# A change to a kernel

A Trainium2 kernel in Tile for eight cores. Each change is traced through the code before it is run; then its result is given, and at the end why.

## The inputs

From the reference program:

~~~python
kernel_name = 'mk_macaron_d1_jaxref_r4_16d556'
_drawn_inputs = setup_float32
def setup_float32(seed: int=0):
    np.random.seed(seed)
    _w = jnp.asarray
    def _L0_attn_setup():
        import jax, jax.numpy as jnp
        import numpy as np
        import math
        B, T, D, H = (2, 512, 256, 16)
        DH = D // H
        def rotate_half(x):
            x1 = x[..., ::2]
            x2 = x[..., 1::2]
            return jnp.stack((-x2, x1), axis=-1).reshape(x.shape)
        key = jax.random.key(0)
        k1, k2, k3 = jax.random.split(key, 3)
        x = jax.random.normal(k1, (B, T, D), dtype=jnp.float32)
        Wqkv = jax.random.normal(k2, (3 * D, D), dtype=jnp.float32) * (1.0 / math.sqrt(D))
        Wo = jax.random.normal(k3, (D, D), dtype=jnp.float32) * (1.0 / math.sqrt(D))
        return {'x': x, 'Wqkv': Wqkv, 'Wo': Wo}
    _L0_attn_in = _L0_attn_setup()
    def _L0_ffn_setup():
        import jax, jax.numpy as jnp
        import numpy as np
        TOP_K = 2
        key = jax.random.key(0)
        ks = jax.random.split(key, 6)
        B, S, D, E = (8, 1024, 256, 8)
        s = 1.0 / np.sqrt(D)
        return {'x': jax.random.normal(ks[0], (B, S, D), dtype=jnp.float32), 'Wr': jax.random.normal(ks[1], (D, E), dtype=jnp.float32) * s, 'br': jnp.zeros((E,), dtype=jnp.float32), 'W1': jax.random.normal(ks[2], (E, D, D), dtype=jnp.float32) * s, 'b1': jnp.zeros((E, D), dtype=jnp.float32), 'W2': jax.random.normal(ks[3], (E, D, D), dtype=jnp.float32) * s, 'b2': jnp.zeros((E, D), dtype=jnp.float32)}
    _L0_ffn_in = _L0_ffn_setup()
    _d = {'L0_attn_x': _L0_attn_in['x'], 'L0_attn_Wqkv': _L0_attn_in['Wqkv'], 'L0_attn_Wo': _L0_attn_in['Wo'], 'L0_ffn_Wr': _L0_ffn_in['Wr'], 'L0_ffn_br': _L0_ffn_in['br'], 'L0_ffn_W1': _L0_ffn_in['W1'], 'L0_ffn_b1': _L0_ffn_in['b1'], 'L0_ffn_W2': _L0_ffn_in['W2'], 'L0_ffn_b2': _L0_ffn_in['b2']}
    _x0 = _d['L0_attn_x']
    _d['L0_attn_x'] = jax.random.normal(jax.random.fold_in(jax.random.key(0), 1), (32, 512, 256), dtype=_x0.dtype)
    del _x0
    return _d
def setup_float32(seed=0):
    import zlib
    import numpy as np
    out = dict(_drawn_inputs(seed))
    spreads = {'L0_ffn_br': (0.0, 0.1), 'L0_ffn_b1': (0.0, 0.1), 'L0_ffn_b2': (0.0, 0.1)}
    factors = {}
    for name, (base, spread) in spreads.items():
        noise = np.random.default_rng([zlib.crc32(name.encode()), seed]).standard_normal(out[name].shape)
        drawn = base * np.exp(spread * noise) if base else spread * noise
        out[name] = jnp.asarray(drawn.astype(out[name].dtype))
    for name, factor in factors.items():
        out[name] = (out[name] * factor).astype(out[name].dtype)
    return out
def setup_inputs():
    return {k: jnp.asarray(v).astype(jnp.bfloat16) for k, v in setup_float32(0).items()}
~~~

## The kernel

This version passes the check below.

~~~python
import itertools
import math
import numpy as np
from concourse import bass, bass_isa, mybir
from concourse.libnrt import PhysicalAddress, get_dma_mask_from_physical, logical_to_physical_core_id
BF = mybir.dt.bfloat16
F32 = mybir.dt.float32
U32 = mybir.dt.uint32
ALU = mybir.AluOpType
ACTF = mybir.ActivationFunctionType
ENG = mybir.EngineType
NB = 4
EPS = 1e-5
SAFE = 1e30
def input_shard_spec():
    return {"L0_attn_x": (("core_a", "core_b", "hbm"), None, None)}
def kernel(tc, ins, outs):
    nc = tc.nc
    out = outs[0]
    x = ins["L0_attn_x"]
    Wqkv, Wo = ins["L0_attn_Wqkv"], ins["L0_attn_Wo"]
    Wr, br = ins["L0_ffn_Wr"], ins["L0_ffn_br"]
    W1, b1, W2, b2 = ins["L0_ffn_W1"], ins["L0_ffn_b1"], ins["L0_ffn_W2"], ins["L0_ffn_b2"]
    import ml_dtypes
    pos = np.arange(512, dtype=np.float64)
    freqs = np.exp(-math.log(10000.0) * np.arange(0, 16, 2) / 16.0)
    rowf = freqs[(np.arange(128) % 16) // 2]
    ang = rowf[:, None] * pos[None, :]
    sign = np.where(np.arange(128) % 2 == 0, -1.0, 1.0)[:, None]
    cs = np.concatenate([np.cos(ang), np.sin(ang) * sign], axis=1).astype(ml_dtypes.bfloat16)
    cs_d = nc.inline_tensor(cs, name="rope_cs")
    ident_d = nc.inline_tensor(np.eye(128).astype(ml_dtypes.bfloat16), name="ident_bf16")
    par = ((np.arange(128) % 32) // 16)[:, None]
    hm_d = nc.inline_tensor(np.concatenate([par == 0, par == 1], axis=1).astype(np.float32), name="head_mask")
    iota_d = nc.inline_tensor(np.tile(np.arange(8, dtype=np.float32), (4, 1)), name="iota8")
    from contextlib import ExitStack
    with ExitStack() as es:
        pool = lambda name, bufs, **kw: es.enter_context(tc.sbuf_pool(name=name, bufs=bufs, **kw))
        cst = pool("cst", 1)
        PIECES = [(0, 0, 4), (1, 0, 4), (2, 0, 4), (3, 0, 2), (3, 2, 2)]
        land = [
            nc.dram_tensor(f"land{i}", (7, n * 128, 256), BF, kind="Internal") for i, (_, _, n) in enumerate(PIECES)
        ]
        lands = [l[:, :, :] for l in land]
        cc = es.enter_context(tc.collective(replica_groups=[list(range(8))], shared_outs=lands, sems=len(PIECES)))
        work = pool("work", 2)
        small = pool("small", 4)
        epool = pool("ep", 16)
        ps = es.enter_context(tc.psum_pool(name="ps", bufs=1))
        def mm_ps(shape, dt, name):
            return ps.tile(shape, dt, name=name, tag="aux", bufs=2)
        x0r = cst.tile([4, 256], BF, name="x0r")
        nc.sync.dma_start(out=x0r[:], in_=x[:, 0, :])
        ident = cst.tile([128, 128], BF, name="ident")
        nc.scalar.dma_start(out=ident[:], in_=ident_d[:, :])
        wr_sb = cst.tile([128, 2, 8], BF, name="wr_sb")
        nc.scalar.dma_start(out=wr_sb[:], in_=Wr[:, :].rearrange("(k p) e -> p k e", p=128))
        br_sb = cst.tile([4, 8], BF, name="br_sb")
        nc.gpsimd.dma_start(out=br_sb[:], in_=br[None, :].to_broadcast([4, 8]))
        iota8 = cst.tile([4, 8], F32, name="iota8")
        nc.gpsimd.dma_start(out=iota8[:], in_=iota_d[:, :])
        xs = []
        for b in range(NB):
            t = cst.tile([128, 4, 256], BF, name=f"x{b}")
            nc.sync.dma_start(out=t[:], in_=x[b, :, :].rearrange("(t p) d -> p t d", p=128))
            xs.append(t)
        b1_sb = cst.tile([8, 256], BF, name="b1_sb")
        nc.gpsimd.dma_start(out=b1_sb[:], in_=b1[:, :])
        hm_sb = cst.tile([128, 2], F32, name="hm_sb")
        nc.gpsimd.dma_start(out=hm_sb[:], in_=hm_d[:, :])
        wqkv_r = cst.tile([128, 6, 256], BF, name="wqkv_r")
        nc.scalar.dma_start(out=wqkv_r[:], in_=Wqkv[:, :].rearrange("(m p) d -> p m d", p=128))
        wo_r = cst.tile([128, 2, 256], BF, name="wo_r")
        nc.scalar.dma_start(out=wo_r[:], in_=Wo[:, :].rearrange("(m p) d -> p m d", p=128))
        cs_sb = cst.tile([128, 2, 512], BF, name="cs_sb")
        nc.scalar.dma_start(out=cs_sb[:], in_=cs_d[:, :].rearrange("p (c t) -> p c t", c=2))
        euler = cst.tile([128, 1], F32, name="euler")
        nc.vector.memset(euler[:], math.e)
        ones1 = cst.tile([128, 1], F32, name="ones1")
        nc.vector.memset(ones1[:], 1.0)
        onesf = cst.tile([128, 128], F32, name="onesf")
        nc.vector.memset(onesf[:], 1.0 / 256.0)
        b2_sb = cst.tile([128, 256], BF, name="b2_sb")
        nc.vector.memset(b2_sb[:], 0.0)
        nc.gpsimd.dma_start(out=b2_sb[0:8, :], in_=b2[:, :])
        ohbs = []
        for i in range(2):
            t = cst.tile([128, 4, 128], BF, name=f"ohb{i}")
            nc.vector.memset(t[:], 0.0)
            ohbs.append(t)
        mhalf = cst.tile([128, 4], F32, name="mhalf")
        nc.vector.memset(mhalf[:], -0.5)
        warm = cst.tile([128, 4], F32, name="warm")
        nc.scalar.activation(out=warm[:], in_=mhalf[:], func=ACTF.Gelu)
        VS = []
        for i in range(NB):
            t = cst.tile([128, 4, 16, 17], BF, name=f"vs{i}")
            nc.vector.memset(t[:, :, :, 16:17], 1.0)
            VS.append(t)
        def rstd_of(var, n):
            ve = small.tile([128, n], F32, name="ve")
            nc.vector.tensor_scalar(out=ve[:], in0=var, scalar1=EPS, scalar2=None, op0=ALU.add)
            r = small.tile([128, n], F32, name="rs")
            nc.gpsimd.tensor_tensor(out=r[:], in0=ve[:], in1=mhalf[:, 0:n], op=ALU.pow)
            return r
        def split_hl(src, shape, name):
            hl = small.tile([128, 2] + shape, BF, name=name)
            nc.vector.tensor_copy(out=hl[:, 0], in_=src)
            nc.vector.tensor_tensor(out=hl[:, 1], in0=src, in1=hl[:, 0], op=ALU.subtract)
            return hl
        def ln_fm_pre(xf):
            cat = small.tile([128, 2, 8], F32, name="cat")
            nc.vector.tensor_copy(out=cat[:, :, 0:4], in_=xf[:])
            nc.vector.tensor_tensor(out=cat[:, :, 4:8], in0=xf[:], in1=xf[:], op=ALU.mult)
            return cat
        def ln_fm_a(xf, cat):
            p = mm_ps([128, 8], F32, "t0p")
            for k in range(2):
                nc.tensor.matmul(p[:], lhsT=onesf[:], rhs=cat[:, k, :], start=k == 0, stop=k == 1)
            mq = small.tile([128, 8], F32, name="mq")
            nc.vector.tensor_copy(out=mq[:], in_=p[:])
            var = small.tile([128, 4], F32, name="var")
            nc.vector.tensor_tensor(out=var[:], in0=mq[:, 0:4], in1=mq[:, 0:4], op=ALU.mult)
            nc.vector.tensor_tensor(out=var[:], in0=mq[:, 4:8], in1=var[:], op=ALU.subtract)
            nc.vector.tensor_scalar(out=var[:], in0=var[:], scalar1=0.0, scalar2=EPS, op0=ALU.max, op1=ALU.add)
            r = small.tile([128, 4], F32, name="rs")
            nc.gpsimd.tensor_tensor(out=r[:], in0=var[:], in1=mhalf[:, 0:4], op=ALU.pow)
            xn = small.tile([128, 2, 4], F32, name="xn0")
            nc.vector.tensor_tensor(
                out=xn[:], in0=xf[:], in1=mq[:, 0:4].unsqueeze(1).to_broadcast([128, 2, 4]), op=ALU.subtract
            )
            return xn, r
        def ln_fm_b(xn, r):
            nc.vector.tensor_tensor(
                out=xn[:], in0=xn[:], in1=r[:].unsqueeze(1).to_broadcast([128, 2, 4]), op=ALU.mult
            )
            return split_hl(xn[:], [2, 4], "xnhl")
        def route_logits(hl, tag):
            p = mm_ps([4, 8], F32, "lgp")
            i = 0
            for k in range(2):
                for q in range(2):
                    nc.tensor.matmul(p[:], lhsT=hl[:, q, k, :], rhs=wr_sb[:, k, :], start=i == 0, stop=i == 3)
                    i += 1
            lg = small.tile([4, 8], F32, name="lg")
            nc.vector.tensor_tensor(out=lg[:], in0=p[:], in1=br_sb[:], op=ALU.add)
            m8 = small.tile([4, 8], F32, name="m8")
            nc.vector.max(out=m8[:], in_=lg[:])
            idx = cst.tile([4, 8], U32, name=f"idx{tag}")
            nc.vector.max_index(out=idx[:], in_max=m8[:], in_values=lg[:])
            return idx
        def fetch(idx, b, w1t, w2t):
            for e in range(2):
                w1t[b, e] = wexp.tile([128, 2, 256], BF, name=f"w1_{b}{e}")
                w2t[b, e] = wexp.tile([128, 2, 256], BF, name=f"w2_{b}{e}")
            ei = [nc.sync.value_load(idx[b : b + 1, e : e + 1], min_val=0, max_val=7) for e in range(2)]
            for src, dst in ((W1, w1t), (W2, w2t)):
                for e in range(2):
                    nc.sync.dma_start(
                        out=dst[b, e][:],
                        in_=src[bass.ds(ei[e], 1), :, :].rearrange("o (k p) f -> p (o k) f", p=128),
                    )
        def onehot(idx):
            idf = small.tile([4, 8], F32, name="idf")
            nc.vector.tensor_copy(out=idf[:], in_=idx[:])
            oh = small.tile([4, 2, 8], BF, name="oh")
            for e in range(2):
                nc.vector.tensor_scalar(
                    out=oh[:, e, :], in0=iota8[:], scalar1=idf[:, e : e + 1], scalar2=None, op0=ALU.is_equal
                )
            return oh
        def onehot_T(oh):
            pt = mm_ps([8, 2, 4], BF, "ohp")
            for e in range(2):
                nc.tensor.transpose(pt[:, e, :], oh[:, e, :], ident[0:4, 0:4])
            ohT = small.tile([8, 2, 4], BF, name="ohT")
            nc.vector.tensor_copy(out=ohT[:], in_=pt[:])
            return ohT
        def bias_select(ohT, tag):
            pb = mm_ps([128, 2, 2, 4], F32, "b1p")
            for ec in range(2):
                nc.tensor.matmul(
                    pb[:, ec], lhsT=b1_sb[:, ec * 128 : ec * 128 + 128], rhs=ohT[:], start=True, stop=True
                )
            b1s = cst.tile([128, 2, 2, 4], F32, name=f"b1s{tag}")
            nc.vector.tensor_copy(out=b1s[:], in_=pb[:])
            ohs = small.tile([8, 4], F32, name="ohs")
            nc.vector.tensor_tensor(out=ohs[:], in0=ohT[:, 0, :], in1=ohT[:, 1, :], op=ALU.add)
            nc.vector.tensor_copy(out=ohbs[tag][0:8], in_=ohs[:].unsqueeze(2).to_broadcast([8, 4, 128]))
            return b1s, ohbs[tag]
        wexp = pool("wexp", 1)
        def ln_sums(src, ts):
            n = len(ts)
            st = small.tile([128, n, 6], F32, name="st")
            mv = small.tile([128, n, 2], F32, name="mv")
            for i, t in enumerate(ts):
                nc.vector.bn_stats(out=st[:, i, :], in_=src[:, t, :])
            for i in range(n):
                nc.vector.bn_aggr(out=mv[:, i, :], in_=st[:, i, :])
            return mv, rstd_of(mv[:, :, 1], n)
        def ln_scale(src, ts, mv, r, act=False, xn=None):
            n = len(ts)
            if xn is None:
                xn = work.tile([128, n, 256], BF, name="xn", bufs=3)
            if act:
                nb = small.tile([128, n], F32, name="nb")
                nc.vector.scalar_tensor_tensor(
                    out=nb[:], in0=mv[:, :, 0], scalar=-1.0, in1=r[:], op0=ALU.mult, op1=ALU.mult
                )
            for i, t in enumerate(ts):
                if act:
                    nc.scalar.activation(
                        out=xn[:, i, :], in_=src[:, t, :], func=ACTF.Identity, bias=nb[:, i : i + 1],
                        scale=r[:, i : i + 1],
                    )
                else:
                    nc.vector.tensor_scalar(
                        out=xn[:, i, :], in0=src[:, t, :], scalar1=mv[:, i, 0:1], scalar2=r[:, i : i + 1],
                        op0=ALU.subtract, op1=ALU.mult,
                    )
            return xn
        def ln_stats(src, ts, xn=None):
            return ln_scale(src, ts, *ln_sums(src, ts), xn=xn)
        evac = lambda: tc.high_priority(offset=400)
        def copy(act, out, in_):
            if act:
                nc.scalar.copy(out=out, in_=in_)
            else:
                nc.vector.tensor_copy(out=out, in_=in_)
        def to_T(xn, n, name, act=False, xT=None):
            p = mm_ps([128, 2, n * 128], BF, "tp")
            for t in range(n):
                for k in range(2):
                    nc.tensor.transpose(
                        p[:, k, t * 128 : t * 128 + 128], xn[:, t, k * 128 : k * 128 + 128], ident[:]
                    )
            if xT is None:
                xT = work.tile([128, 2, n * 128], BF, name=name)
            with evac():
                copy(act, xT[:], p[:])
            return xT
        def ffn_h(b, xT, n, r, hT, e):
            p = ps.tile([128, 2, 512], F32, name="sc", tag="sc", bufs=3)
            for ec in range(2):
                for k in range(2):
                    nc.tensor.matmul(
                        p[:, ec, 0 : n * 128], lhsT=r[0][b, e][:, k, ec * 128 : ec * 128 + 128], rhs=xT[:, k, :],
                        start=k == 0, stop=k == 1,
                    )
            for ec in range(2):
                nc.scalar.activation(
                    out=hT[:, e * 2 + ec, :], in_=p[:, ec, 0 : n * 128], func=ACTF.Gelu,
                    bias=r[2][:, ec, e, b : b + 1],
                )
        def ffn_o(b, hT, src, dst, ts, tp, r):
            p = mm_ps([128, 2, 256], F32, "fo")
            for tt in range(2):
                t = tp * 2 + tt
                nc.tensor.matmul(p[:, tt, :], lhsT=r[3][:, b, :], rhs=b2_sb[:], start=True, stop=False)
                for e in range(2):
                    for ec in range(2):
                        nc.tensor.matmul(
                            p[:, tt, :], lhsT=hT[:, e * 2 + ec, t * 128 : t * 128 + 128],
                            rhs=r[1][b, e][:, ec, :], start=False, stop=e == 1 and ec == 1,
                        )
            d0 = ts[0] + tp * 2
            with evac():
                nc.vector.scalar_tensor_tensor(
                    out=dst[:, d0 : d0 + 2, :], in0=p[:], scalar=0.25, in1=src[:, tp * 2 : tp * 2 + 2, :],
                    op0=ALU.mult, op1=ALU.add,
                )
        t0 = {}
        def token0_hidden():
            w1t, w2t, b1s = r1[0], r1[1], r1[2]
            p = mm_ps([128, 4, 2, 2], F32, "h0p")
            for b in range(NB):
                for e in range(2):
                    for ec in range(2):
                        i = 0
                        for k in range(2):
                            for q in range(2):
                                nc.tensor.matmul(
                                    p[:, b, e, ec : ec + 1], lhsT=w1t[b, e][:, k, ec * 128 : ec * 128 + 128],
                                    rhs=hl1[:, q, k, b : b + 1], start=i == 0, stop=i == 3,
                                )
                                i += 1
            h0 = small.tile([128, 4, 2, 2], F32, name="h0")
            nc.vector.tensor_tensor(out=h0[:], in0=p[:], in1=b1s[:].rearrange("p c e b -> p b e c"), op=ALU.add)
            g0 = small.tile([128, 16], F32, name="g0")
            nc.scalar.activation(out=g0[:], in_=h0[:].rearrange("p b e c -> p (b e c)"), func=ACTF.Gelu)
            t0["ghl"] = split_hl(g0[:], [16], "ghl")
        def proj_fm(w, off, hl, name):
            p = mm_ps([128, 2, 4], F32, name)
            for vt in range(2):
                i = 0
                for k in range(2):
                    for q in range(2):
                        nc.tensor.matmul(
                            p[:, vt, :], lhsT=w[:, k, off + vt * 128 : off + 128 + vt * 128], rhs=hl[:, q, k, :],
                            start=i == 0, stop=i == 3,
                        )
                        i += 1
            return p
        def token0_gen():
            p = mm_ps([128, 2, 4], F32, "o0p")
            w2t, ohb, ghl = r1[1], r1[3], t0["ghl"]
            o0 = small.tile([128, 2, 4], F32, name="o0")
            for fc in range(2):
                for b in range(NB):
                    o = p[:, fc, b : b + 1]
                    nc.tensor.matmul(
                        o, lhsT=b2_sb[:, fc * 128 : fc * 128 + 128], rhs=ohb[:, b, 0:1], start=True, stop=False
                    )
                    for e in range(2):
                        for ec in range(2):
                            for q in range(2):
                                c = b * 4 + e * 2 + ec
                                nc.tensor.matmul(
                                    o, lhsT=w2t[b, e][:, ec, fc * 128 : fc * 128 + 128], rhs=ghl[:, q, c : c + 1],
                                    start=False, stop=e == 1 and ec == 1 and q == 1,
                                )
                nc.vector.tensor_copy(out=o0[:, fc, :], in_=p[:, fc, :])
                if fc == 0:
                    yield
            x01 = small.tile([128, 2, 4], F32, name="x01")
            nc.vector.scalar_tensor_tensor(
                out=x01[:], in0=o0[:], scalar=0.25, in1=x0f[:], op0=ALU.mult, op1=ALU.add
            )
            cat = ln_fm_pre(x01)
            yield
            hl = ln_fm_b(*ln_fm_a(x01, cat))
            yield
            p = proj_fm(wT, 512, hl, "v0p")
            v0 = small.tile([128, 2, 4], F32, name="v0")
            nc.vector.tensor_copy(out=v0[:], in_=p[:])
            vhl = split_hl(v0[:], [2, 4], "vhl")
            yield
            p = proj_fm(woT, 0, vhl, "w0p")
            x02 = small.tile([128, 2, 4], F32, name="x02")
            nc.vector.tensor_tensor(out=x02[:], in0=p[:], in1=x01[:], op=ALU.add)
            cat = ln_fm_pre(x02)
            yield
            hl2 = ln_fm_b(*ln_fm_a(x02, cat))
            yield
            t0["idx"] = route_logits(hl2, 1)
            oh = onehot(t0["idx"])
            yield
            ohT = onehot_T(oh)
            yield
            t0["r2"] = ({}, {}) + bias_select(ohT, 1)
            yield
        def qkv_gen(b, state):
            xn = ln_stats(x1s[b], range(4))
            vs = VS[b]
            yield
            xT = to_T(xn, 4, "xTq", b == 0)
            yield
            for i in (1, 0):
                raw = work.tile([128, 2, 512], BF, name="raw")
                for m in range(2):
                    p = mm_ps([128, 512], F32, "qk")
                    for k in range(2):
                        c = i * 256 + m * 128
                        nc.tensor.matmul(
                            p[:], lhsT=wT[:, k, c : c + 128], rhs=xT[:, k, :], start=k == 0, stop=k == 1
                        )
                    with evac():
                        copy(b == 0, raw[:, m, :], p[:])
                    if m == 0:
                        yield
                swp = work.tile([128, 2, 512], BF, name="swp")
                nc.sync.dma_start(out=swp[0:128:2], in_=raw[1:128:2])
                nc.sync.dma_start(out=swp[1:128:2], in_=raw[0:128:2])
                t1 = work.tile([128, 2, 512], BF, name="t1", bufs=1)
                nc.vector.tensor_tensor(
                    out=t1[:], in0=raw[:], in1=cs_sb[:, 0:1, :].to_broadcast([128, 2, 512]), op=ALU.mult
                )
                t2 = work.tile([128, 2, 512], BF, name="t2", bufs=1)
                (nc.gpsimd if b else nc.vector).tensor_tensor(
                    out=t2[:], in0=swp[:], in1=cs_sb[:, 1:2, :].to_broadcast([128, 2, 512]), op=ALU.mult
                )
                rot = work.tile([128, 2, 512], BF, name=("qT", "kT")[i], bufs=(4, 2)[i])
                nc.vector.tensor_tensor(out=rot[:], in0=t1[:], in1=t2[:], op=ALU.add)
                if i == 0:
                    state["q"] = rot
                else:
                    state["k"] = []
                    for par in range(2):
                        kp = work.tile([128, 2, 512], BF, name=f"k{par}", bufs=4)
                        nc.vector.tensor_scalar(
                            out=kp[:], in0=rot[:], scalar1=hm_sb[:, par : par + 1], scalar2=None, op0=ALU.mult
                        )
                        state["k"].append(kp)
                yield
            for tp in range(2):
                p = mm_ps([128, 2, 256], F32, "v")
                for tt in range(2):
                    t = tp * 2 + tt
                    for k in range(2):
                        nc.tensor.matmul(
                            p[:, tt, :], lhsT=xT[:, k, t * 128 : t * 128 + 128], rhs=wT[:, k, 512:768],
                            start=k == 0, stop=k == 1,
                        )
                with evac():
                    nc.vector.tensor_copy(
                        out=vs[:, tp * 2 : tp * 2 + 2, :, 0:16].rearrange("p t h d -> p (t h) d"),
                        in_=p[:].rearrange("p t (h d) -> p (t h) d", d=16),
                    )
                yield
        KINDS = {
            "a0": [(0, 0, 256)],
            "mx": [(1, 128, 128), (3, 384, 128)],
            "b0": [(0, 256, 256)],
            "b1": [(1, 256, 256)],
            "b2": [(2, 256, 256)],
        }
        def burst(state, loc, m, kind):
            qT, kk = state["q"], state["k"]
            pp = [ps.tile([128, 2, 512], F32, name="sc", tag="sc", bufs=3) for _ in range(2)]
            EE = [epool.tile([128, 2, 512], BF, name="E") for _ in range(2)]
            off = 0
            for j, q0, n in KINDS[kind]:
                for par in range(2):
                    for r in range(4):
                        rr = slice(32 * r, 32 * r + 32)
                        nc.tensor.matmul(
                            pp[r // 2][:, r % 2, off : off + n], lhsT=kk[par][rr, m, j * 128 : j * 128 + 128],
                            rhs=qT[rr, m, q0 : q0 + n], start=True, stop=True,
                        )
                        for i in range(q0 // 128, (q0 + n) // 128):
                            loc[m * 8 + r * 2 + par, j, i] = (EE[r // 2], r % 2, off + i * 128 - q0)
                    off += n
            for p, E in zip(pp, EE):
                nc.scalar.activation(out=E[:], in_=p[:], func=ACTF.Exp, scale=0.25)
                if kind in ("a0", "b2"):
                    v = E[:].rearrange("p k (e q) -> p (k e) q", e=2)[:, :, 0:128]
                elif kind == "mx":
                    v = E[:].rearrange("p k (e q) -> p (k e) q", q=128)
                else:
                    continue
                nc.gpsimd.affine_select(
                    out=v, in_=v, pattern=[[0, v.shape[1]], [1, 128]],
                    compare_op=ALU.is_ge, fill=0.0, base=0, channel_multiplier=-1,
                )
        def pv_part(b, loc, m, half, pv, js, first):
            vs = VS[b]
            for h in range(8):
                for i in range(2 * half, 2 * half + 2):
                    for j in range(i + 1):
                        if j not in js:
                            continue
                        E, bank, c = loc[m * 8 + h, j, i]
                        nc.tensor.matmul(
                            pv[:, i % 2, h, :], lhsT=E[:, bank, c : c + 128], rhs=vs[:, j, m * 8 + h, :],
                            start=first, stop=False, skip_group_check=True,
                        )
                        first = False
        def pv_norm(b, m, half, pv, o_sb):
            rc = small.tile([128, 2, 8], F32, name="rc")
            with evac():
                nc.vector.reciprocal(out=rc[:], in_=pv[:, :, :, 16])
                o_v = o_sb[:, 2 * half : 2 * half + 2, m * 128 : m * 128 + 128]
                nc.vector.tensor_tensor(
                    out=o_v.rearrange("p i (h d) -> p i h d", d=16),
                    in0=pv[:, :, :, 0:16], in1=rc[:].unsqueeze(3).to_broadcast([128, 2, 8, 16]), op=ALU.mult,
                )
                junk = small.tile([128, 2, 8], F32, name="junk")
                nc.vector.scalar_tensor_tensor(
                    out=junk[:], in0=rc[:], scalar=1.0, in1=pv[:, :, :, 16], op0=ALU.mult, op1=ALU.add,
                    accum_out=sums[:, b * 4 + half * 2 + m : b * 4 + half * 2 + m + 1],
                )
        CHECKED = [ENG.PE, ENG.DVE, ENG.Pool]
        def guard_flag(lo, hi):
            n = hi - lo
            p = mm_ps([1, n], F32, "gs")
            nc.tensor.matmul(p[:], lhsT=ones1[:], rhs=sums[:, lo:hi], start=True, stop=True)
            good = small.tile([1, n], F32, name="good")
            flag = small.tile([1, 1], U32, name="flag")
            with evac():
                nc.vector.tensor_scalar(out=good[:], in0=p[:], scalar1=SAFE, scalar2=None, op0=ALU.is_lt)
                nc.vector.tensor_reduce(out=flag[:], in_=good[:], axis=mybir.AxisListType.X, op=ALU.min)
            return flag
        def guard(label, part):
            ok = nc.values_load(flags[label][0:1, 0:1], engines=CHECKED, min_val=0, max_val=1)
            with tc.If(ok == 0, preferred_fallthrough_block=False):
                done = tails_done[part]
                exact_attention(part[0], done["o"], done["ts"])
                done["redo"]()
        def exact_attention(b, o_sb, ts):
            qT, kk, vs = states[b]["q"], states[b]["k"], VS[b]
            nt, nj = len(ts), ts[-1] + 1
            q0, n = ts[0] * 128, nt * 128
            ident32 = work.tile([128, 128], F32, name="g_id", bufs=1)
            nc.vector.tensor_copy(out=ident32[:], in_=ident[:])
            for h0 in range(0, 16, 4):
                oTu = work.tile([128, 512], F32, name="g_o", bufs=1)
                nc.vector.memset(oTu[:], 0.0)
                for h in range(h0, h0 + 4):
                    m, r, par = h // 8, (h % 8) // 2, h % 2
                    rr = slice(32 * r, 32 * r + 32)
                    s = work.tile([128, 4, 512], F32, name="g_s", bufs=1)
                    for j0 in range(0, nj, 2):
                        p = ps.tile([128, 2, 512], F32, name="sc", tag="sc", bufs=3)
                        for j in range(j0, j0 + 2):
                            nc.tensor.matmul(
                                p[:, j - j0, 0:n], lhsT=kk[par][rr, m, j * 128 : j * 128 + 128],
                                rhs=qT[rr, m, q0 : q0 + n], start=True, stop=True,
                            )
                        nc.vector.tensor_scalar(
                            out=s[:, j0 : j0 + 2, 0:n], in0=p[:, :, 0:n], scalar1=0.25, scalar2=None, op0=ALU.mult
                        )
                    sv = s[:, 0:nj, 0:n]
                    nc.gpsimd.affine_select(
                        out=sv, in_=sv, pattern=[[-128, nj], [1, n]], compare_op=ALU.is_ge, fill=-3e38, base=q0,
                        channel_multiplier=-1,
                    )
                    mk = work.tile([128, 512], F32, name="g_k", bufs=1)
                    nc.vector.tensor_reduce(
                        out=mk[:, 0:n], in_=sv.rearrange("p j q -> p q j"), axis=mybir.AxisListType.X, op=ALU.max
                    )
                    mx = work.tile([128, 512], F32, name="g_m", bufs=1)
                    nc.gpsimd.partition_all_reduce(mx[:, 0:n], mk[:, 0:n], 128, bass_isa.ReduceOp.max)
                    nc.vector.tensor_tensor(
                        out=sv, in0=sv, in1=mx[:, 0:n].unsqueeze(1).to_broadcast([128, nj, n]), op=ALU.subtract
                    )
                    nc.vector.tensor_scalar(out=sv, in0=sv, scalar1=-100.0, scalar2=None, op0=ALU.max)
                    E = work.tile([128, 4, 512], BF, name="g_e", bufs=1)
                    ev = E[:, 0:nj, 0:n]
                    nc.gpsimd.tensor_tensor(
                        out=ev, in0=euler[:].unsqueeze(2).to_broadcast([128, nj, n]), in1=sv, op=ALU.pow
                    )
                    g = slice(32 * (h - h0), 32 * (h - h0) + 17)
                    po = mm_ps([128, 512], F32, "gO")
                    for j in range(nj):
                        nc.tensor.matmul(
                            po[g, 0:n], lhsT=vs[:, j, h, :], rhs=E[:, j, 0:n], start=j == 0, stop=j == nj - 1
                        )
                    nc.vector.tensor_copy(out=oTu[g, 0:n], in_=po[g, 0:n])
                pt = mm_ps([128, 4, 128], F32, "gT")
                for i in range(nt):
                    nc.tensor.transpose(pt[:, i, :], oTu[:, i * 128 : i * 128 + 128], ident32[:])
                ptv = pt[:, 0:nt, :].rearrange("p i (g d) -> p i g d", d=32)
                rc = small.tile([128, 4, 4], F32, name="g_rc")
                nc.vector.reciprocal(out=rc[:, 0:nt], in_=ptv[:, :, :, 16])
                nc.vector.tensor_tensor(
                    out=o_sb[:, ts[0] : nj, h0 * 16 : h0 * 16 + 64].rearrange("p i (g d) -> p i g d", d=16),
                    in0=ptv[:, :, :, 0:16], in1=rc[:, 0:nt].unsqueeze(3).to_broadcast([128, nt, 4, 16]),
                    op=ALU.mult,
                )
        def pv_half(b, loc, m, half, o_sb):
            pv = mm_ps([128, 2, 8, 17], F32, "pv")
            pv_part(b, loc, m, half, pv, (3, 2, 1, 0), True)
            pv_norm(b, m, half, pv, o_sb)
        tails_done = {}
        def tail_gen(b, o_sb, ts, y, check=None):
            n = len(ts)
            x2 = work.tile([128, n, 256], BF, name="x2", bufs=4)
            made = {}
            def project(oT, tp):
                p = mm_ps([128, 2, 256], F32, "wo")
                for tt in range(2):
                    t = tp * 2 + tt
                    for k in range(2):
                        nc.tensor.matmul(
                            p[:, tt, :], lhsT=oT[:, k, t * 128 : t * 128 + 128], rhs=woT[:, k, :],
                            start=k == 0, stop=k == 1,
                        )
                d0 = ts[0] + tp * 2
                with evac():
                    nc.vector.tensor_tensor(
                        out=x2[:, tp * 2 : tp * 2 + 2, :], in0=p[:], in1=x1s[b][:, d0 : d0 + 2, :], op=ALU.add
                    )
            def redo():
                oT = to_T(o_sb[:, ts[0] : ts[-1] + 1, :], n, "oT")
                for tp in range(n // 2):
                    project(oT, tp)
                if "xn" in made:
                    ln_stats(x2, range(n), made["xn"])
                if "xT" in made:
                    to_T(made["xn"], n, "xT", xT=made["xT"])
            tails_done[b, ts[0]] = {"o": o_sb, "ts": ts, "redo": redo}
            oT = to_T(o_sb[:, ts[0] : ts[-1] + 1, :], n, "oT")
            yield
            for tp in range(n // 2):
                project(oT, tp)
                if tp < n // 2 - 1:
                    yield
            if check:
                guard(check, (b, ts[0]))
            xn = made["xn"] = ln_stats(x2, range(n))
            yield
            xT = made["xT"] = to_T(xn, n, "xT")
            yield
            r2 = t0["r2"]
            hT = work.tile([128, 4, n * 128], BF, name="hT", bufs=3)
            for e in range(2):
                ffn_h(b, xT, n, r2, hT, e)
                yield
            for tp in range(n // 2):
                ffn_o(b, hT, x2, y, ts, tp, r2)
                yield
        def links(arm):
            base = arm.logical - arm.logical % 8
            node = arm.node_id_4
            t0_ = logical_to_physical_core_id(base, node)
            masks = {
                q: get_dma_mask_from_physical(logical_to_physical_core_id(base + q, node), t0_) for q in range(1, 8)
            }
            return arm.logical % 8, PhysicalAddress.from_phys(t0_, node_id=node), masks
        def send(i):
            b, ta, n = PIECES[i]
            src = ys[b][:, ta : ta + n, :]
            for arm in tc.SwitchCoreId([ENG.Pool], n=128):
                r, tgt, masks = links(arm)
                if r:
                    cc.remote_dma(
                        land[i][r - 1, :, :].rearrange("(t p) d -> p t d", p=128), src, remote_sem=cc.sems[i],
                        pid=tgt.pnc, routing_id=tgt.rid, dma_engine_mask=masks[r],
                    )
        def collect(i, last=False):
            b, ta, n = PIECES[i]
            for arm in tc.SwitchCoreId([ENG.Pool, ENG.SP] + ([ENG.Activation] if last else []), n=128):
                r, tgt, masks = links(arm)
                if r == 0:
                    inc = sum(bin(v).count("1") for v in masks.values())
                    cc.wait_inc(cc.sems[i], inc, acquire=[lands[i]])
                    tok = slice(ta * 128, (ta + n) * 128)
                    nc.sync.dma_start(
                        out=out[b, tok, :].rearrange("(t p) d -> p t d", p=128), in_=ys[b][:, ta : ta + n, :]
                    )
                    for q in range(1, 8):
                        eng = nc.scalar if last and q % 2 else nc.sync
                        eng.dma_start(out=out[q * 4 + b, tok, :], in_=land[i][q - 1, :, :])
        x1s = [cst.tile([128, 4, 256], BF, name=f"x1_{b}") for b in range(NB)]
        ys = [cst.tile([128, 4, 256], BF, name=f"y{b}") for b in range(NB)]
        states = [{} for _ in range(NB)]
        wT = cst.tile([128, 2, 768], BF, name="wT")
        woT = cst.tile([128, 2, 256], BF, name="woT")
        sums = cst.tile([128, 16], F32, name="sums")
        xns = []
        order = tc.manual_schedule(engines={ENG.PE, ENG.Activation})
        order.__enter__()
        with tc.manual_schedule(engines={ENG.DVE}):
            p = mm_ps([128, 2, 4], BF, "x0p")
            for k in range(2):
                nc.tensor.transpose(p[:, k, :], x0r[:, k * 128 : k * 128 + 128], ident[0:4, 0:4])
            x0f = cst.tile([128, 2, 4], F32, name="x0f")
            nc.vector.tensor_copy(out=x0f[:], in_=p[:])
            lnf = ln_fm_a(x0f, ln_fm_pre(x0f))
            ls0 = ln_sums(xs[0], range(4))
            hl1 = ln_fm_b(*lnf)
            idx = route_logits(hl1, 0)
            w1t, w2t = {}, {}
            for b in range(NB):
                fetch(idx, b, w1t, w2t)
            oh = onehot(idx)
            ohT = onehot_T(oh)
            xns.append(ln_scale(xs[0], range(4), *ls0))
            b1s, ohb = bias_select(ohT, 0)
            r1 = (w1t, w2t, b1s, ohb)
            xT = to_T(xns[0], 4, "xT")
            wtp = ps.tile([128, 2, 1024], BF, name="sc", tag="sc", bufs=3)
            for k in range(2):
                for m in range(6):
                    nc.tensor.transpose(
                        wtp[:, k, m * 128 : m * 128 + 128], wqkv_r[:, m, k * 128 : k * 128 + 128], ident[:]
                    )
                for m in range(2):
                    nc.tensor.transpose(
                        wtp[:, k, 768 + m * 128 : 896 + m * 128], wo_r[:, m, k * 128 : k * 128 + 128], ident[:]
                    )
            lss = [None, ln_sums(xs[1], range(4))]
            lss.append(ln_sums(xs[2], range(4)))
            nc.scalar.copy(out=wT[:], in_=wtp[:, :, 0:768])
            nc.scalar.copy(out=woT[:], in_=wtp[:, :, 768:1024])
            xns.append(ln_scale(xs[1], range(4), *lss[1]))
        def step(g, n=1):
            for _ in range(n):
                if g is not None:
                    next(g, None)
        g_qkv, g_qkv1 = qkv_gen(0, states[0]), qkv_gen(1, states[1])
        hTs = {}
        def fo(b, tp):
            ffn_o(b, hTs[b], xs[b], x1s[b], range(4), tp, r1)
        for b in range(NB):
            hTs[b] = work.tile([128, 4, 512], BF, name="hT", bufs=3)
            ffn_h(b, xT, 4, r1, hTs[b], 0)
            if b:
                fo(b - 1, 0)
            if b == 3:
                step(g_qkv, 2)
            ffn_h(b, xT, 4, r1, hTs[b], 1)
            if b == 0:
                lss.append(ln_sums(xs[3], range(4)))
            if b < 3:
                xT = to_T(xns[b + 1], 4, "xT")
            if b:
                fo(b - 1, 1)
            if b < 2:
                xns.append(ln_scale(xs[b + 2], range(4), *lss[b + 2], True))
            if b == 1:
                step(g_qkv)
            if b == 2:
                step(g_qkv, 3)
                step(g_qkv1)
        token0_hidden()
        cc.wait_entry_barrier(synchronizes=lands)
        ORDER = [
            (0, "a0"), (0, "mx"), (1, "a0"), (1, "mx"),
            (0, "b2"), (0, "b1"), (0, "b0"), (1, "b2"), (1, "b1"), (1, "b0"),
        ]
        FLAGS = {(1, 6): ("p", 0, 4), (2, 6): ("q", 4, 8), (3, 2): ("r", 8, 12), (3, 6): ("s", 12, 14)}
        GUARDS = {(1, 9): ("p", (0, 0)), (2, 9): ("q", (1, 0))}
        flags = {}
        FETCH = {(1, 1): 0, (1, 9): 1, (2, 9): 2, (3, 3): 3}
        FIRST = ["MK", "MK", "KQ", "AQ", "KQ", "BKQ", "QK", "F", "CKN", "FQK"]
        MID = ["MQ", "XQ", "TQ", "AQ", "TT", "BQ", "Q", "", "CN", ""]
        LAST = ["M1", "11X00", "OOT", "AOT", "OT", "B", "H", "HT", "TTC", "TTH"]
        pend = g_next = g_tok = None
        tails = {}
        g_next = g_qkv
        for b in range(NB):
            loc = {}
            last = b == NB - 1
            o_sb = work.tile([128, 4, 256], BF, name="o_sb", bufs=4)
            if b == 0:
                g_tok = token0_gen()
            g_mine = g_next
            if b == 0:
                g_next = g_qkv1
            else:
                g_next = g_after
            g_after = None
            g_tail = tails[b - 1] = tail_gen(b - 1, pend[4], range(4), ys[b - 1], last and "r") if b else None
            g_old = itertools.chain(tails[1], tails[0]) if last else None
            g_half = tail_gen(b, o_sb, range(0, 2), ys[b], "s") if last else None
            for g, (m, kind) in enumerate(ORDER):
                burst(states[b], loc, m, kind)
                if g == 6 and b + 2 < NB:
                    g_after = qkv_gen(b + 2, states[b + 2])
                    step(g_after)
                if (b, g) in GUARDS:
                    guard(*GUARDS[b, g])
                for c in (FIRST if b == 0 else LAST if last else MID)[g] + {(1, 0): "K", (2, 7): "0"}.get((b, g), ""):
                    if c == "M":
                        step(g_mine)
                    elif c == "K":
                        with evac():
                            step(g_tok)
                    elif c == "O":
                        step(g_old)
                    elif c in "01":
                        step(tails[int(c)])
                    elif c == "T":
                        step(g_tail)
                    elif c == "H":
                        step(g_half)
                    elif c == "Q":
                        step(g_next)
                    elif c == "N":
                        step(g_after)
                    elif c == "F":
                        fo(3, 0 if g < 9 else 1)
                    elif c == "X":
                        pv_half(*pend)
                    else:
                        m_, half = {"A": (0, 0), "B": (1, 0), "C": (0, 1)}[c]
                        pv_half(b, loc, m_, half, o_sb)
                if (b, g) in FLAGS:
                    label, lo, hi = FLAGS[b, g]
                    flags[label] = guard_flag(lo, hi)
                if (b, g) in FETCH:
                    fetch(t0["idx"], FETCH[b, g], t0["r2"][0], t0["r2"][1])
                if last and g == 2:
                    send(1)
                if last and g == 4:
                    send(0)
                if last and g == 7:
                    collect(1)
                if last and g == 9:
                    collect(0)
                    send(2)
            pend = (b, loc, 1, 1, o_sb)
        pv = mm_ps([128, 2, 8, 17], F32, "pv")
        pv_part(3, loc, 1, 1, pv, (3, 2, 1), True)
        step(g_half, 1)
        pv_part(3, loc, 1, 1, pv, (0,), False)
        pv_norm(3, 1, 1, pv, o_sb)
        step(g_half, 1)
        g_b = tail_gen(3, o_sb, range(2, 4), ys[3], "t")
        flags["t"] = guard_flag(14, 16)
        step(g_b, 2)
        step(g_half)
        send(3)
        collect(2)
        step(g_b, 4)
        send(4)
        collect(3, True)
        collect(4, True)
        order.__exit__(None, None, None)
~~~

## The check

Each version is built for the chip and then run in the instruction-level simulator with its race detector on. The run must end, and the outputs must be finite and agree with the reference within bounds. A version can fail by a data race, a semaphore race, a deadlock, NaN or inf, wrong values, a read of memory that it has not written, or a refusal by the build. The simulator fills memory that was never written with NaN and refuses most reads of bytes that still belong to an earlier tile. Tile gives a tile its slot at its first write; tiles of one tag take their slots in the order in which the code first writes them, while other ready work may be reordered; a deadlock over slots is found when the kernel is built.

## Change 1, to the kernel above

~~~diff
--- before.py
+++ after.py
@@ -376,7 +376,7 @@
                     out=t1[:], in0=raw[:], in1=cs_sb[:, 0:1, :].to_broadcast([128, 2, 512]), op=ALU.mult
                 )
                 t2 = work.tile([128, 2, 512], BF, name="t2", bufs=1)
-                (nc.gpsimd if b else nc.vector).tensor_tensor(
+                (nc.gpsimd if b and not i else nc.vector).tensor_tensor(
                     out=t2[:], in0=swp[:], in1=cs_sb[:, 1:2, :].to_broadcast([128, 2, 512]), op=ALU.mult
                 )
                 rot = work.tile([128, 2, 512], BF, name=("qT", "kT")[i], bufs=(4, 2)[i])
@@ -587,6 +587,7 @@
                     yield
             if check:
                 guard(check, (b, ts[0]))
+            yield
             xn = made["xn"] = ln_stats(x2, range(n))
             yield
             xT = made["xT"] = to_T(xn, n, "xT")
@@ -713,9 +714,12 @@
         GUARDS = {(1, 9): ("p", (0, 0)), (2, 9): ("q", (1, 0))}
         flags = {}
         FETCH = {(1, 1): 0, (1, 9): 1, (2, 9): 2, (3, 3): 3}
-        FIRST = ["MK", "MK", "KQ", "AQ", "KQ", "BKQ", "QK", "F", "CKN", "FQK"]
-        MID = ["MQ", "XQ", "TQ", "AQ", "TT", "BQ", "Q", "", "CN", ""]
-        LAST = ["M1", "11X00", "OOT", "AOT", "OT", "B", "H", "HT", "TTC", "TTH"]
+        PLAN = [
+            ["MK", "MK", "KQ", "AQ", "KQ", "BKQ", "QK", "F", "CK", "FQK"],
+            ["KMQ", "XQ", "TQ", "AQ", "TT", "BQ", "Q", "Q", "C", "T"],
+            ["MQ", "XQ", "TQ", "AQ", "TT", "BQ", "Q", "Q", "C0", "T"],
+            ["", "X1", "1100T", "AOT", "OTT", "BO", "OH", "THH", "CTT", "TTH"],
+        ]
         pend = g_next = g_tok = None
         tails = {}
         g_next = g_qkv
@@ -736,12 +740,12 @@
             g_half = tail_gen(b, o_sb, range(0, 2), ys[b], "s") if last else None
             for g, (m, kind) in enumerate(ORDER):
                 burst(states[b], loc, m, kind)
-                if g == 6 and b + 2 < NB:
+                if g == 4 and b + 2 < NB:
                     g_after = qkv_gen(b + 2, states[b + 2])
                     step(g_after)
                 if (b, g) in GUARDS:
                     guard(*GUARDS[b, g])
-                for c in (FIRST if b == 0 else LAST if last else MID)[g] + {(1, 0): "K", (2, 7): "0"}.get((b, g), ""):
+                for c in PLAN[b][g]:
                     if c == "M":
                         step(g_mine)
                     elif c == "K":
@@ -789,7 +793,7 @@
         step(g_half, 1)
         g_b = tail_gen(3, o_sb, range(2, 4), ys[3], "t")
         flags["t"] = guard_flag(14, 16)
-        step(g_b, 2)
+        step(g_b, 3)
         step(g_half)
         send(3)
         collect(2)
~~~

### Trace

**Step 1. The hunks in order.**
- `qkv_gen`: the engine of the `t2` product. For `b > 0` and `i == 1` it moves from `nc.gpsimd` to `nc.vector`. Buffers: `swp`, `cs_sb`, `t2`, all BF in SBUF.
- `tail_gen`: one extra `yield` after the guard and before `ln_stats`. Every later piece of a tail moves one step later.
- `PLAN` replaces `FIRST`/`MID`/`LAST`: it changes which generator advances at which `(b, g)`.
- `g == 6` becomes `g == 4`: `qkv_gen(b + 2)` is created, and its first step taken, two bursts earlier (`xn` tag, 3 slots; `st`, `mv`).
- `for c in PLAN[b][g]`: the added characters for `(1, 0)` and `(2, 7)` now sit inside the table.
- `step(g_b, 2)` becomes `step(g_b, 3)`.

**Step 2. `t2` on the Vector engine.** Inputs `swp[:]` and `cs_sb[:, 1:2, :]` are both in SBUF, start at partition 0 and cover 128 partitions. The output is SBUF. Is the operand legal there? Batch 0 already used this instruction form, and the Trainium skill's VectorE page warns only about two SBUF inputs starting in different quadrants; here both start in quadrant 0. `t2` has one slot, and its reader `rot` follows in the same pass, so Tile's dependencies order them. Closed.

**Step 3. Counting a tail's steps.** With n = 4 the yields come after: 1 `oT`; 2 `project(oT, 0)`; 3 `project(oT, 1)` plus guard (new); 4 `ln_stats`; 5 `to_T` into `xT`; 6 and 7 the two `ffn_h`; 8 `ffn_o` tp 0; 9 `ffn_o` tp 1. Formerly there were eight. With n = 2: 1 `oT`; 2 project plus guard; 3 `ln_stats`; 4 `xT`; 5, 6 `ffn_h`; 7 `ffn_o`.

**Step 4. Are q, k and v ready for each batch?** `qkv_gen` has eight yields: LN, `xT`, k twice, q twice, v twice.
- Batch 0: six steps in the prologue, then `M` at g0 and g1, making eight. `A` at g3 reads `VS[0]` afterwards.
- Batch 1: one step in the prologue, `Q` at b = 0 g2, g3, g4, g5, g6, g9, making seven. `M` in `"KMQ"` is the eighth.
- Batch 2: one step at b = 0 g4, then `Q` at b = 1 g0, g1, g2, g3, g5, g6, g7: eight. The LN reads `x1s[2]`, written by `fo(2, 0)` and `fo(2, 1)` in the prologue's last trip.
- Batch 3: one step at b = 1 g4, then seven `Q` in b = 2: eight. `x1s[3]` was written by `fo(3, ...)` at b = 0 g7 and g9.

So `PLAN[3]` needs no `M`, and the earlier creation at g == 4 reads only finished rows.

**Step 5. Token-0 path.** `token0_gen` has nine yields. `PLAN[0]` holds `K` at g0, g1, g2, g4, g5, g6, g8, g9: eight. `"KMQ"` gives the ninth, which sets `t0["r2"]`. The first use is `FETCH` at `(1, 1)`, later in the code. No change of supply.

**Step 6. Guards against the new yield.** At b = 1, `T` runs at g2 and twice at g4: three steps, so `x2` of batch 0 is complete. `guard("p", (0, 0))` runs at g9 before the characters, with `"xn"` not in `made`; `redo` would rewrite `x2` only, and the `T` at g9 then runs `ln_stats` on it. Batch 1 behaves alike at `(2, 9)`. Flag "r" is made at `(3, 2)` after `X` at g1, and the guard is in tail 2's third step at g4. Flag "s" is made at `(3, 6)` and its guard lies in `g_half`'s second step at g7. `step(g_b, 3)` passes `oT`, project and guard, and `ln_stats`; flag "t" is made just before, and four more steps reach 7. All of these hold.

**Step 7. `xn` slots.** From b0 g4 on the order is qkv2 (b0 g4, read by `to_T` at b1 g0), qkv3 (b1 g4, read at b2 g0), tail 0 (b1 g9, read at b2 g8 by `0`), tail 1 (b2 g9, read at b3 g1), tail 2 (b3 g4, read at g7), `g_half` (b3 g7, read at g9) and `g_b` (`step(g_b, 3)`, read in `step(g_b, 4)`). At most two are alive at once against three slots. No cycle here.

**Step 8. Tail 1 in the last batch, against the sends.** In b = 2 tail 1 gets `T` at g2, `TT` at g4, `T` at g9: four steps. In b = 3:
- g0 `""`: nothing.
- g1 `"X1"`: step 5, `xT`.
- g2 `"1100T"`: `1`, `1` give steps 6 and 7, the two `ffn_h`; `0`, `0` give tail 0 the same; `T` starts tail 2.
- g3 `"AOT"`: `O` gives step 8, `ffn_o` tp 0, the first write of `ys[1]`.
- g4 `"OTT"`: `O` gives step 9, the second half of `ys[1]`.

Is the send behind those writes? The unchanged lines after the character loop are

`if last and g == 2:` / `send(1)`

and `send(1)` takes `b, ta, n = PIECES[1]`, that is (1, 0, 4), so `src = ys[1][:, 0:4, :]`. It is issued in the code at the end of g2, when tail 1 stands at step 7. The only writer of `ys[1]` is `ffn_o(b, hT, x2, y, ts, tp, r2)` inside `tail_gen(1, ...)`, first reached at g3. In the earlier table, `"M1"`, `"11X00"`, `"OOT"` put both `O` steps ahead of the same `send(1)`.

**Step 9. Can Tile repair the order?** Tile derives dependencies from the order in which accesses are traced. A read traced before the write yields a write-after-read edge, so `ffn_o` waits for the remote DMA, not the reverse. `ys[1]` is a `cst` tile with no memset and no earlier writer. The DMA therefore reads bytes that nobody has written, on every core with `r != 0`, on any schedule.

**Step 10. Tail 0 likewise.** Tail 0 has four steps by b1 g9, the fifth at b2 g8, the sixth and seventh at b3 g2. `g_old` chains tail 1 then tail 0: `O` at g5 exhausts tail 1 and gives tail 0 step 8, and `O` at g6 gives step 9. But `send(0)` is at `g == 4`, reading `ys[0]` before its first write at g5. The same fault again, later.

**Step 11. The remaining sends.** Tail 2: `T` at g2, g3, g4 twice, g7, g8 twice, g9 twice: nine steps, finished before `send(2)` at g9. `g_half`: g6, g7 twice, g9, then three after the loop: seven, before `send(3)`. `g_b` has seven before `send(4)`. `collect(1)` at g7 and `collect(0)` at g9 read the local `ys` after g4 and g6. These are in order.

**Step 12. Weighing.** The table moved the `O` steps to g3 to g6, while `send(1)` and `send(0)` stayed at g2 and g4. Both reads precede the tile's first write on every schedule. The forecast is that the first thing met is a read of unwritten memory, at `send(1)`. Should that read be let through, NaN would travel into `land[1]` and then `out`, a lesser possibility; a complaint by the builder about a tile read without a slot is another.

Verdict before the run: it reads memory that it has not written, or goes out of bounds (chance of passing: 3 in 100).

### Result

The version read memory that it had not written, or went out of bounds.

~~~text
concourse.bass_interp.WorkerFailure: Worker process crashed during simulation: 3 (exit code 1), 5 (exit code 1), 7 (exit code 1)
Worker 3 raised RuntimeError: Attempt to read data for sbuf tensor y1_173 (id: 37) accessed memory that's uninitialized
(The other workers' errors are in this exception's `raised`, and on stderr.)
~~~

## Trying a fix

Steps 8 to 10 found this fault. Worker 3's "y1_173 ... uninitialized" is `ys[1]`, which `send(1)` reads at g2 before the tail's `O` steps at g3 and g4; `send(0)` has the same slip. Each send must follow its tail's ninth step: g4 and g6. That keeps `PLAN`.

~~~diff
--- before.py
+++ after.py
@@ -776,7 +776,7 @@
                 if (b, g) in FETCH:
                     fetch(t0["idx"], FETCH[b, g], t0["r2"][0], t0["r2"][1])
-                if last and g == 2:
+                if last and g == 4:
                     send(1)
-                if last and g == 4:
+                if last and g == 6:
                     send(0)
                 if last and g == 7:
~~~

At the end of g4 tail 1 has finished both `ffn_o` calls, and at the end of g6 tail 0 has too, so each send reads a fully written tile. `collect(1)` at g7 and `collect(0)` at g9 still follow, and each piece keeps its own landing buffer and semaphore. The risk left is a slot cycle or race that the early read hid, in the moved tails; the counts above show none. Chance of passing: 88 in 100.

The patched version passed the check.

The run confirms a full pass with both sends moved, but not on a chip, where the patched version was not run. It cures the fault: each transfer now reads a finished tile, and the new table, the extra `yield` and the Vector-engine product stay. The sends give up their earlier places in the code. The `send(0)` line was never tested alone, so its need rests on the printed order. The code shows no other send to mend.

## Why change 1 failed

A read is bound to the writes traced before it. A later write can only wait for that read; it cannot feed it. The rule comes from the code order, with the checker's refusal of unwritten memory.

In the passing kernel, a tail of eight steps and `"M1"`, `"11X00"`, `"OOT"` finished tail 1 before `send(1)` at g2. The send's fixed place was safe only through that count.

On a chip (not run), stale SBUF bytes from seven cores would reach `land` and then `out` for those batches: harm, by the code.

The trace in hindsight. Step 8 decided it with the count of tail 1's steps, and step 9 named the read that the run then refused. The counts of yields, `Q`, `K`, `T`, `O` and `H` recount as stated.

Step 1 has one slip: "the added characters for `(1, 0)` and `(2, 7)` now sit inside the table". The `K` stays at (1, 0), though now ahead of `M` and `Q`, but the `0` moved from g7 to g8, in `"C0"`; step 7 uses g8 correctly.

The result settles step 12's doubt about the builder: the program was built and failed in simulation, at the read. Step 10's fault at `send(0)` is not in the message, and the patched version moved both sends at once, so no run shows it alone; the printed lines establish it.

To carry over. When a change adds a yield to a generator or reshuffles the table that advances it, recount for each fixed-position `send` and `collect` which step has run by then, and check that every `ffn_o` writing the `ys` rows that it reads is traced before it.
